# A change to a kernel

A Trainium2 kernel in raw Bass. Each change is traced through the code before it is run; then its result is given, and at the end why.

## The inputs

From the reference program:

~~~python
kernel_name = 'mk_decoder_postln_d1_seqx_r8_c645d6'
~~~

The reference program's inputs, by name, type and shape:

~~~text
x: float32 [32, 64, 256]
ctx_512: float32 [32, 64, 64]
L0_attn_w_q: float32 [256, 256]
L0_attn_w_k: float32 [256, 256]
L0_attn_w_v: float32 [256, 256]
L0_attn_w_o: float32 [256, 256]
L0_ffn_gate_w: float32 [8, 256]
L0_ffn_w1: float32 [8, 128, 256]
L0_ffn_w2: float32 [8, 256, 128]
L0_ffn_w3: float32 [8, 128, 256]
L0_ffn_ws1: float32 [128, 256]
L0_ffn_ws2: float32 [256, 128]
L0_ffn_ws3: float32 [128, 256]
~~~

## The kernel

This version passes the check below. Parts that the changes do not touch are left out, as marked.

~~~python
from contextlib import ExitStack
import concourse.bass as bass
import numpy as np
from concourse import mybir
F32 = mybir.dt.float32
F32R = mybir.dt.float32r
F16 = mybir.dt.float16
BF16 = mybir.dt.bfloat16
ALU = mybir.AluOpType
ACT = mybir.ActivationFunctionType
AX = mybir.AxisListType
RMAX = bass.bass_isa.ReduceOp.max
RADD = bass.bass_isa.ReduceOp.add
P = 128
SEQ = 64
HID = 256
KC = HID // P
NE = 8
NB = 5
SH = 16
SD = HID // SH
SP_ = SH // 2
XP = 16
XD = 8
EPS = 1e-5
QB = 127.0
MAGIC = 12582912.0
TINY = 1e-30
C_IDENT = 0
C_SELA = C_IDENT + P
C_SELB = C_SELA + SP_ * P
C_DUP = C_SELB + XP * P
C_COS = C_DUP + P
C_SIN = C_COS + SD
C_MASKA = C_SIN + SD
C_HALF = C_MASKA + 2
C_RANK = C_HALF + 2
C_END = C_RANK + NE
# ... lines 39 to 60 left out
    def __init__(self, base, shift=0):
        self.base, self.shift = base, shift
        self.later = not isinstance(base, int) or base > 0
def decoder_layer(nc, x, x_perm, ctx_in, wq, wk, wv, wo, gate, w1, w2, w3, ws1, ws2, ws3, const, out):
    ntiles = x.shape[0]
    with ExitStack() as stack:
        def sb(name, shape, dt=F32):
            return stack.enter_context(nc.sbuf_tensor(name, shape, dt))
        def bank(name):
            return stack.enter_context(nc.psum_tensor(name, [P, 512], F32))
        def sem(name):
            return stack.enter_context(nc.semaphore(name))
        rises = {}
        def sig(name, per=1):
            handle = sem(name)
            rises[name] = per
            return handle
        def at(t, handle, n):
            per = rises[handle.name]
            return t.base * per + (t.shift * per + n)
        cst = sb("cst", [P, C_END])
        ident = cst[:, C_IDENT:C_IDENT + P]
        ident16 = sb("ident16", [P, P], F16)
        identb = sb("identb", [P, P], BF16)
# ... lines 85 to 102 left out
        COLS = (2 * NE + 2) * P + NE
        w13 = sb("w13", [P, KC, COLS])
        w13h = sb("w13h", [P, KC, COLS], F32R)
        w13l = sb("w13l", [P, KC, COLS], F32R)
# ... lines 107 to 117 left out
        xq = sb("xq", [P, HID], BF16)
        xqT = sb("xqT", [P, KC, P], BF16)
# ... lines 120 to 126 left out
        ks = sb("ks", [P, SP_, 2, 2, SEQ], F16)
# ... lines 128 to 171 left out
        PA = [bank("PA0"), bank("PA1")]
        PB = [bank("PB0"), bank("PB1")]
        UP = [bank("UP0"), bank("UP1")]
        TR = bank("TR")
        ACC = bank("ACC")
        ld_att, ld_ffn, ld_cst = [sem(f"ld_att{k}") for k in range(4)], sem("ld_ffn"), sem("ld_cst")
        set_up = sem("set_up")
        cst16 = sem("cst16")
        wabs_ready, wsum_ready, wchain = sem("wabs_ready"), sem("wsum_ready"), sem("wchain")
        watt_ready, ffn_hi, ffn_lo = sem("watt_ready"), sem("ffn_hi"), sem("ffn_lo")
# ... lines 182 to 185 left out
        xqT_ps, xqT_ready = sig("xqT_ps"), sig("xqT_ready")
        rnd_ready, rnd2_ready = sig("rnd_ready"), sig("rnd2_ready")
        scales = sig("scales")
        qk_ps, rope_ready, rope_sum = sig("qk_ps", 2), sig("rope_ready", 2), sig("rope_sum")
        qk_hi, q_lo, k_lo = sig("qk_hi", 2), sig("q_lo"), sig("k_lo")
        v_ps, gvd_ready, v_ready = sig("v_ps"), sig("gvd_ready"), sig("v_ready")
        qs_ps, ks_ps, qs_ready = sig("qs_ps"), sig("ks_ps"), sig("qs_ready")
        ks_even, ks_odd = sig("ks_even"), sig("ks_odd")
        sA_ps, mA_done, mhA_ready, mpA_ready = sig("sA_ps", 2), sig("mA_done", 2), sig("mhA_ready"), sig("mpA_ready")
        mTA_ps, mTA_ready = sig("mTA_ps"), sig("mTA_ready")
        eA_ps, probsA_ready, oA_ps = sig("eA_ps", 2), sig("probsA_ready", 2), sig("oA_ps")
        rsA_ready, att_ready, quant2 = sig("rsA_ready"), sig("att_ready"), sig("quant2", 3)
        xq2_ready, xq2T_ps, xq2T_ready, wo_ps = sig("xq2_ready"), sig("xq2T_ps"), sig("xq2T_ready"), sig("wo_ps")
        resA_ready, bnA, varA_ready = sig("resA_ready"), sig("bnA"), sig("varA_ready")
# ... lines 200 to 203 left out
        vB_ready, x1_hi, x1_lo = sig("vB_ready"), sig("x1_hi"), sig("x1_lo")
# ... lines 205 to 209 left out
        bnB, varB_ready, epsB, powB, rstdB_ready, x2_ready = (sig("bnB"), sig("varB_ready"), sig("epsB"), sig("powB"), sig("rstdB_ready"),
                                                        sig("x2_ready"))
        xT_ps, xTh_ready, xTl_ready = sig("xT_ps"), sig("xTh_ready"), sig("xTl_ready")
# ... lines 213 to 215 left out
        hTh_ready, hTl_ready, down_ps = sig("hTh_ready", NB), sig("hTl_ready", NB), sig("down_ps", NB)
# ... lines 217 to 219 left out
        def settle(eng):
            if eng not in held:
                held[eng] = sem(f"held{len(held)}")
            eng.sem_inc(held[eng], 1)
        def chain(eng, t, handle):
            count = [0]
            def link(ins):
                count[0] += 1
                ins.then_inc(handle, 1)
                eng.wait_ge(handle, at(t, handle, count[0]))
            return link
        def twice(ap, n):
            return ap.rearrange("p (n o d) -> p n o d", n=n, o=1).broadcast_to([P, n, 2, 32])
        def each(ap, n, d):
            return ap.rearrange("p (n o) -> p n o", o=1).broadcast_to([P, n, d])
        def heads(ap, d):
            return ap.rearrange("p (h d) -> p h d", d=d)
        LEFT_HI, LEFT_LO = slice(0, 3, 2), slice(1, 4, 2)
        RIGHT_HI, RIGHT_LO = slice(0, 4, 3), slice(1, 3)
        def width(n):
            return P if n == 0 else 2 * P
        def run(eng, turn, after={}):
            def single(i):
                turn(*[Tile(i - k) if 0 <= i - k < ntiles else None for k in range(-1, 4)])
            for i in range(-1, 8):
                single(i)
                if i + 1 in after:
                    after[i + 1]()
            with eng.Fori(8, ntiles - 1) as i:
                turn(Tile(i, 1), Tile(i), Tile(i, -1), Tile(i, -2), Tile(i, -3))
            for i in range(ntiles - 1, ntiles + 3):
                single(i)
        def rows(dram, t):
            if isinstance(t.base, int):
                n = t.base + t.shift
                return dram[n:n + 1].rearrange("a p c -> (a p) c")
            return dram[bass.ds(t.base + t.shift, 1)].rearrange("a p c -> (a p) c")
        block = stack.enter_context(nc.Block())
        @block.sync
        def _(sp):
            sp.dma_start(cst[:], const).then_inc(ld_cst, 16)
            for n, w in enumerate((wq, wk, wv, wo)):
                sp.dma_start(watt[:, n], w).then_inc(ld_att[n], 16)
            def load_x(t):
                if t.later:
                    sp.wait_ge(rnd_ready, at(t, rnd_ready, 0))
                sp.dma_start(xin[:], rows(x, t)).then_inc(xin_ld, 16)
            def load_residual(t):
                if t.later:
                    sp.wait_ge(resA_ready, at(t, resA_ready, 0))
                sp.dma_start(xres[:], rows(x_perm, t)).then_inc(xres_ld, 16)
            def load_context(t):
                if t.later:
                    sp.wait_ge(c_ready, at(t, c_ready, 0))
                sp.dma_start(ctxt[:], rows(ctx_in, t)).then_inc(ctxt_ld, 16)
            def load_context_v(t):
                if t.later:
                    sp.wait_ge(vB_ready, at(t, vB_ready, 0))
                for half in range(2):
                    sp.dma_start(ctxd[half * SEQ:(half + 1) * SEQ],
                                 rows(ctx_in, t).rearrange("(b k) d -> k b d", b=2)).then_inc(ctxd_ld, 16)
            def store(t):
                sp.wait_ge(y_ready, at(t, y_ready, 1))
                sp.dma_start(rows(out, t), y[:]).then_inc(y_out, 16)
            load_x(Tile(0))
            load_residual(Tile(0))
            load_context(Tile(0))
            load_context_v(Tile(0))
            for kc in range(KC):
                view = w13[:, kc, 0:NE * 2 * P].rearrange("p (b m n) -> p b m n", b=NE // 2, m=2)
                for m, w in enumerate((w1, w3)):
                    sp.dma_start(view[:, :, m], w[kc].rearrange("p (b n) -> p b n", b=NE // 2)).then_inc(ld_ffn, 16)
                for m, w in enumerate((ws1, ws3)):
                    first = (2 * NE + m) * P
                    sp.dma_start(w13[:, kc, first:first + P], w[kc]).then_inc(ld_ffn, 16)
            sp.dma_start(w13[:, :, (2 * NE + 2) * P:], gate).then_inc(ld_ffn, 16)
            sp.dma_start(w2f[:, 0:NE], w2).then_inc(ld_ffn, 16)
            sp.dma_start(w2f[:, NE], ws2).then_inc(ld_ffn, 16)
            load_x(Tile(1))
            load_x(Tile(2))
            for n in (1, 2):
                load_context(Tile(n))
                load_residual(Tile(n))
                load_context_v(Tile(n))
                load_x(Tile(n + 2))
            with sp.Fori(3, ntiles - 2) as i:
                load_context(Tile(i))
                load_residual(Tile(i))
                store(Tile(i, -3))
                load_context_v(Tile(i))
                load_x(Tile(i, 2))
            for n in (ntiles - 2, ntiles - 1):
                load_context(Tile(n))
                load_residual(Tile(n))
                store(Tile(n - 3))
                load_context_v(Tile(n))
            for n in (3, 2, 1):
                store(Tile(ntiles - n))
            sp.wait_ge(y_out, 16 * ntiles)
        FFN_LOADS = 16 * (4 * KC + 3)
        @block.vector
        def _(dve):
            V = nc.vector
# ... lines 323 to 340 left out
            def wlink(ins):
                nonlocal links
                links += 1
                ins.then_inc(wchain, 1)
                dve.wait_ge(wchain, links)
# ... lines 346 to 348 left out
            def ternary(k):
                wlink(V.tensor_scalar(wround[:], watt[:, k].rearrange("p k n -> p (k n)"), winv[:, k:k + 1], MAGIC,
                                      ALU.mult, ALU.add))
                wlink(V.tensor_scalar(wround[:], wround[:], MAGIC, 1.0, ALU.subtract, ALU.min))
                wlink(V.tensor_scalar(dest[k], wround[:].rearrange("p (k n) -> p k n", k=KC), -1.0, None, ALU.max))
# ... lines 354 to 361 left out
            wlink(V.tensor_scalar(v_c[:], wscale[:, 2:3], 1.0 / QB, None, ALU.mult))
            V.tensor_scalar(o_c[:], wscale[:, 3:4], 1.0 / QB, None, ALU.mult).then_inc(watt_ready, 1)
            def ternary_v_o():
                ternary(2)
                ternary(3)
                dve.sem_inc(watt_ready, 1)
            def low_parts_w13(kc):
                dve.wait_ge(ffn_hi, kc + 1)
                V.tensor_tensor(w13l[:, kc], w13[:, kc], w13h[:, kc].bitcast(F32), ALU.subtract).then_inc(ffn_lo, 1)
            def sums(t, st, res, res_ready, bn):
                dve.wait_ge(res_ready, at(t, res_ready, 1))
                V.bn_stats(st[:, 0:6], res[:]).then_inc(bn, 1)
            def mean_variance(t, st, bn, var_ready):
                dve.wait_ge(bn, at(t, bn, 1))
                settle(dve)
                V.bn_aggr(st[:, 6:8], st[:, 0:6]).then_inc(var_ready, 1)
            def quantise(t):
                link = chain(dve, t, quant)
                dve.wait_ge(xin_ld, at(t, xin_ld, 16))
                link(V.tensor_reduce(ga[:, 0:1], xin[:], axis=AX.X, op=ALU.max, apply_absolute_value=True))
                if t.later:
                    dve.wait_ge(scales, at(t, scales, 0))
                V.tensor_scalar(ga[:, 1:2], ga[:, 0:1], EPS, None, ALU.add).then_inc(g_ready, 1)
                link(V.tensor_scalar(ga[:, 2:3], ga[:, 0:1], EPS, 1.0 / QB, ALU.add, ALU.mult))
                link(V.reciprocal(ga[:, 2:3], ga[:, 2:3]))
                if t.later:
                    dve.wait_ge(xq_ready, at(t, xq_ready, 0))
                V.tensor_scalar(rnd[:], xin[:], ga[:, 2:3], MAGIC, ALU.mult, ALU.add).then_inc(rnd_ready, 1)
# ... lines 390 to 396 left out
                                           in1=table.rearrange("p (o d) -> p o d", o=1).broadcast_to([P, 2 * SH, SD]),
                                           op0=ALU.mult, op1=ALU.mult).then_inc(rope_ready, 1)
            def mask_k(t):
                dve.wait_ge(ks_ps, at(t, ks_ps, 1))
                if t.later:
                    dve.wait_ge(eA_ps, at(t, eA_ps, 0))
                V.tensor_scalar(ks[:, :, :, 0].rearrange("p h b t -> p (h b) t"), heads(PA[1][:].bitcast(F16), SEQ),
                                cst[:, C_MASKA:C_MASKA + 1], None, ALU.mult).then_inc(ks_even, 1)
            def maxima_a(t):
                for k in range(2):
                    dve.wait_ge(sA_ps, at(t, sA_ps, k + 1))
                    V.tensor_reduce(mA[:, k * 8:k * 8 + 8], heads(PA[k][:], SEQ), axis=AX.X,
                                    op=ALU.max).then_inc(mA_done, 1)
            def high_maxima_a(t):
                dve.wait_ge(mA_done, at(t, mA_done, 2))
                if t.later:
                    dve.wait_ge(mTA_ps, at(t, mTA_ps, 0))
                V.tensor_copy(mpA[:, 0:SH], mA[:]).then_inc(mhA_ready, 1)
            def low_maxima_a(t):
                dve.wait_ge(mhA_ready, at(t, mhA_ready, 1))
                V.tensor_tensor(mpA[:, SH:2 * SH], mA[:], mpA[:, 0:SH], ALU.subtract).then_inc(mpA_ready, 1)
            def normalise_a(t):
                dve.wait_ge(oA_ps, at(t, oA_ps, 1))
# ... lines 420 to 447 left out
            def copy_context(t):
                dve.wait_ge(cs_ps, at(t, cs_ps, 1))
                if t.later:
                    dve.wait_ge(eB_ps, at(t, eB_ps, 0))
                V.tensor_copy(cs[:].rearrange("p c b h t -> p (c b h t)"), PB[1][:].bitcast(F16)).then_inc(cs_ready, 1)
            def maxima_b(t, ks_):
                for k in ks_:
                    dve.wait_ge(sB_ps, at(t, sB_ps, k + 1))
                    V.tensor_reduce(mB[:, k * 8:k * 8 + 8], heads(PB[k % 2][:], SEQ), axis=AX.X,
                                    op=ALU.max).then_inc(mB_done, 1)
            def high_maxima_b(t):
                dve.wait_ge(mB_done, at(t, mB_done, 4))
                if t.later:
                    dve.wait_ge(mTB_ps, at(t, mTB_ps, 0))
                V.tensor_copy(mpB[:, 0:2 * XP], mB[:]).then_inc(mhB_ready, 1)
            def low_maxima_b(t):
                dve.wait_ge(mhB_ready, at(t, mhB_ready, 1))
                V.tensor_tensor(mpB[:, 2 * XP:4 * XP], mB[:], mpB[:, 0:2 * XP], ALU.subtract).then_inc(mpB_ready, 1)
# ... lines 466 to 474 left out
            def x_low(t):
                dve.wait_ge(xTh_ready, at(t, xTh_ready, 1))
                V.tensor_tensor(xTl[:], TR[:, 0:HID].rearrange("p (k t) -> p k t", k=KC), xTh[:].bitcast(F32),
                                ALU.subtract).then_inc(xTl_ready, 1)
# ... lines 479 to 499 left out
            def gated(t, n):
                w, k = width(n), n % 2
                dve.wait_ge(th_ready, at(t, th_ready, n + 1))
                V.scalar_tensor_tensor(out=ug[:, k, 0:w], in0=th[:, k, 0:w], scalar=1.0, in1=UP[k][:, 0:w],
                                       op0=ALU.add, op1=ALU.mult).then_inc(u_ready, 1)
# ... lines 505 to 520 left out
            def h_low(t, n):
                w, k = width(n), n % 2
                dve.wait_ge(hTh_ready, at(t, hTh_ready, n + 1))
                V.tensor_tensor(hTl[:, k, 0:w], TR[:, 0:w], hTh[:, k, 0:w].bitcast(F32),
                                ALU.subtract).then_inc(hTl_ready, 1)
# ... lines 526 to 531 left out
            def turn(n, a, b, c, d):
# ... lines 533 to 592 left out
                    gated(c, 4)
                    times_up(c, 4)
                    h_low(c, 3)
                if n:
                    quantise(n)
            dve.wait_ge(ld_cst, 16)
            dve.wait_ge(cst16, 1)
            run(dve, turn, {0: ternary_v_o, 1: lambda: low_parts_w13(0), 2: lambda: low_parts_w13(1)})
        @block.scalar
        def _(act):
            S = nc.scalar
            act.wait_ge(ld_cst, 16)
            S.copy(ident16[:], ident)
            S.copy(identb[:], ident)
            S.copy(selA[:], cst[:, C_SELA:C_SELB])
            S.copy(selB[:], cst[:, C_SELB:C_DUP]).then_inc(cst16, 1)
            def high_parts():
                act.wait_ge(ld_ffn, FFN_LOADS)
                for kc in range(KC):
                    S.copy(w13h[:, kc], w13[:, kc]).then_inc(ffn_hi, 1)
                S.copy(w2h[:], w2f[:]).then_inc(ffn_hi, 1)
            def normalise(dst, res, st):
                return S.activation(dst, res, ACT.Identity, scale=st[:, 8:9], bias=st[:, 10:11])
            def round_x(t):
                act.wait_ge(rnd_ready, at(t, rnd_ready, 1))
                if t.later:
                    act.wait_ge(xqT_ps, at(t, xqT_ps, 0))
                S.activation(xq[:], rnd[:], ACT.Copy, bias=-MAGIC).then_inc(xq_ready, 1)
            def round_att(t):
                act.wait_ge(rnd2_ready, at(t, rnd2_ready, 1))
                if t.later:
                    act.wait_ge(xq2T_ps, at(t, xq2T_ps, 0))
                S.activation(xq2[:], rnd2[:], ACT.Copy, bias=-MAGIC).then_inc(xq2_ready, 1)
            def copy_xqT(t):
                act.wait_ge(xqT_ps, at(t, xqT_ps, 1))
                if t.later:
                    act.wait_ge(v_ps, at(t, v_ps, 0))
                S.copy(xqT[:], PA[0][:, 0:P].bitcast(BF16).rearrange("p (k t) -> p k t", k=KC)).then_inc(xqT_ready, 1)
            def qk_high(t):
                act.wait_ge(rope_sum, at(t, rope_sum, 1))
                if t.later:
                    act.wait_ge(ks_ps, at(t, ks_ps, 0))
                S.copy(qk_parts[:, 0:SP_, LEFT_HI], twice(rope[:, 0:HID], SP_)).then_inc(qk_hi, 1)
                S.copy(qk_parts[:, SP_:2 * SP_, RIGHT_HI], twice(rope[:, HID:2 * HID], SP_)).then_inc(qk_hi, 1)
            def v_heads(t):
                act.wait_ge(v_ps, at(t, v_ps, 1))
                S.copy(gvd[:], PA[1][:, 0:2]).then_inc(gvd_ready, 1)
                act.wait_ge(gvd_ready, at(t, gvd_ready, 1))
                if t.later:
# ... lines 642 to 647 left out
                last.then_inc(v_ready, 1)
            def copy_stacks_a(t):
                act.wait_ge(qs_ps, at(t, qs_ps, 1))
                if t.later:
                    act.wait_ge(eA_ps, at(t, eA_ps, 0))
                S.copy(qs[:], heads(PA[0][:].bitcast(F16), P)).then_inc(qs_ready, 1)
                act.wait_ge(ks_even, at(t, ks_even, 1))
                S.activation(ks[:, :, :, 1].rearrange("p h b t -> p (h b) t"), heads(PA[1][:].bitcast(F16), SEQ), ACT.Copy,
                             scale=cst[:, C_MASKA + 1:C_MASKA + 2]).then_inc(ks_odd, 1)
            def copy_maxima_a(t):
                act.wait_ge(mTA_ps, at(t, mTA_ps, 1))
                if t.later:
                    act.wait_ge(eA_ps, at(t, eA_ps, 0))
                S.copy(mTA[:], PA[0][:, 0:P // 2].bitcast(BF16)).then_inc(mTA_ready, 1)
            def exp_a(t):
                if t.later:
                    act.wait_ge(oA_ps, at(t, oA_ps, 0))
                for k in range(2):
                    act.wait_ge(eA_ps, at(t, eA_ps, k + 1))
                    S.activation(probsA[:, 4 * k:4 * k + 4].rearrange("p h t -> p (h t)"), PA[k][:], ACT.Exp,
                                 scale=ga[:, 5:6]).then_inc(probsA_ready, 1)
            def copy_xq2T(t):
                act.wait_ge(xq2T_ps, at(t, xq2T_ps, 1))
                if t.later:
                    act.wait_ge(wo_ps, at(t, wo_ps, 0))
                S.copy(xq2T[:], TR[:, 0:P].bitcast(BF16).rearrange("p (k t) -> p k t", k=KC)).then_inc(xq2T_ready, 1)
            def norm_a(t):
                act.wait_ge(rstdA_ready, at(t, rstdA_ready, 1))
# ... lines 676 to 681 left out
            def copy_stacks_b(t):
                act.wait_ge(xs_ps, at(t, xs_ps, 1))
                if t.later:
                    act.wait_ge(eB_ps, at(t, eB_ps, 0))
                S.copy(xs[:], heads(PB[0][:].bitcast(F16), P)).then_inc(xs_ready, 1)
            def copy_maxima_b(t):
                act.wait_ge(mTB_ps, at(t, mTB_ps, 1))
                if t.later:
                    act.wait_ge(eB_ps, at(t, eB_ps, 0))
                S.copy(mTB[:], PB[0][:, 0:P // 2].bitcast(BF16)).then_inc(mTB_ready, 1)
# ... lines 692 to 698 left out
            def x_high(t):
                act.wait_ge(xT_ps, at(t, xT_ps, 1))
                if t.later:
                    act.wait_ge(up_ps, at(t, up_ps, 0))
                S.copy(xTh[:], TR[:, 0:HID].rearrange("p (k t) -> p k t", k=KC)).then_inc(xTh_ready, 1)
# ... lines 704 to 709 left out
            def norm_c(t):
                act.wait_ge(rstdC_ready, at(t, rstdC_ready, 1))
                if t.later:
                    act.wait_ge(y_out, at(t, y_out, 0))
                normalise(y[:], resC[:], stC).then_inc(y_ready, 1)
            def gate_tanh(t):
                act.wait_ge(up_ps, at(t, up_ps, 1))
                if t.later:
                    act.wait_ge(s_ready, at(t, s_ready, 0))
                S.activation(tanh_g[:], UP[0][:, 2 * P:2 * P + NE], ACT.Tanh, scale=0.5).then_inc(gate_th, 1)
# ... lines 720 to 737 left out
            def turn(n, a, b, c, d):
                if a:
                    copy_xqT(a)
                if d:
                    h_high(d, 4)
                if a:
                    v_heads(a)
                    qk_high(a)
                if b:
                    copy_xq2T(b)
                if c:
                    norm_b(c)
                    x_high(c)
                if b:
                    norm_a(b)
                if a:
                    copy_stacks_a(a)
                if c:
                    gate_tanh(c)
                    tanh_up(c, 0)
                if b:
                    copy_stacks_b(b)
                if d:
                    norm_c(d)
                if c:
                    tanh_up(c, 1)
                    h_high(c, 0)
                    tanh_up(c, 2)
                if a:
                    copy_maxima_a(a)
                if c:
                    h_high(c, 1)
                if a:
                    exp_a(a)
                if c:
                    tanh_up(c, 3)
                if b:
                    copy_maxima_b(b)
                if c:
                    h_high(c, 2)
                if b:
                    exp_b(b, (0, 1))
                if c:
                    tanh_up(c, 4)
                    h_high(c, 3)
                if b:
                    exp_b(b, (2, 3))
                if a:
                    round_att(a)
                if n:
                    round_x(n)
            run(act, turn, {1: high_parts})
        @block.gpsimd
        def _(pool):
            G = nc.gpsimd
            pool.wait_ge(wabs_ready, 4)
            G.partition_all_reduce(wsum[:], wabs[:], P, RADD).then_inc(wsum_ready, 1)
            pool.wait_ge(wsum_ready, 1)
            pool.wait_ge(set_up, 2)
            def low_parts_w2(experts):
                pool.wait_ge(ffn_hi, KC + 1)
                G.tensor_tensor(w2l[:, experts], w2f[:, experts], w2h[:, experts].bitcast(F32), ALU.subtract).then_inc(w2_lo, 1)
            def rstd(t, var_ready, st, eps_added, powered, rstd_ready):
                pool.wait_ge(var_ready, at(t, var_ready, 1))
                settle(pool)
                G.tensor_scalar(st[:, 9:10], st[:, 6:7], -1.0, None, ALU.mult)
                G.tensor_scalar(st[:, 7:8], st[:, 7:8], EPS, None, ALU.add).then_inc(eps_added, 1)
                pool.wait_ge(eps_added, at(t, eps_added, 1))
                G.tensor_tensor(st[:, 8:9], st[:, 7:8], neghalf[:], ALU.pow).then_inc(powered, 1)
                pool.wait_ge(powered, at(t, powered, 1))
                G.tensor_tensor(st[:, 10:11], st[:, 9:10], st[:, 8:9], ALU.mult).then_inc(rstd_ready, 1)
            def largest_g(t):
                pool.wait_ge(g_ready, at(t, g_ready, 1))
                if t.later:
                    pool.wait_ge(scales, at(t, scales, 0))
                settle(pool)
                G.partition_all_reduce(gall[:], ga[:, 1:2], P, RMAX).then_inc(gall_ready, 1)
                pool.wait_ge(gall_ready, at(t, gall_ready, 1))
# ... lines 816 to 832 left out
            def q_low(t):
                pool.wait_ge(qk_hi, at(t, qk_hi, 1))
                G.tensor_tensor(qk_parts[:, 0:SP_, LEFT_LO], twice(rope[:, 0:HID], SP_), qk_parts[:, 0:SP_, LEFT_HI],
                                ALU.subtract).then_inc(q_lo, 1)
            def k_low(t):
                pool.wait_ge(qk_hi, at(t, qk_hi, 2))
                G.tensor_tensor(qk_parts[:, SP_:2 * SP_, RIGHT_LO], twice(rope[:, HID:2 * HID], SP_),
                                qk_parts[:, SP_:2 * SP_, RIGHT_HI], ALU.subtract).then_inc(k_lo, 1)
# ... lines 841 to 880 left out
            def x1_low(t):
                pool.wait_ge(x1_hi, at(t, x1_hi, 1))
                G.tensor_tensor(x_parts[:, :, LEFT_LO], twice(x1[:], 8), x_parts[:, :, LEFT_HI],
                                ALU.subtract).then_inc(x1_lo, 1)
# ... lines 885 to 889 left out
            def turn(n, a, b, c, d):
                if a:
                    token_scales(a)
                    add_rope(a)
                if c:
                    residual_b(c)
                if a:
                    q_low(a)
                    k_low(a)
                if b:
                    context_parts(b)
                if c:
                    rstd(c, varB_ready, stB, epsB, powB, rstdB_ready)
                if b:
                    rstd(b, varA_ready, stA, epsA, powA, rstdA_ready)
                    x1_low(b)
                    context_v(b)
                if d:
                    rstd(d, varC_ready, stC, epsC, powC, rstdC_ready)
                if a:
                    largest_c(a)
                if n:
                    largest_g(n)
            pool.wait_ge(watt_ready, 1)
            run(pool, turn, {1: lambda: low_parts_w2(slice(0, NE // 2)), 2: lambda: low_parts_w2(slice(NE // 2, NE + 1))})
        @block.tensor
        def _(pe):
            T = nc.tensor
            pe.wait_ge(cst16, 1)
            pe.wait_ge(set_up, 2)
            pe.wait_ge(watt_ready, 1)
            def transpose_xq(t):
                pe.wait_ge(xq_ready, at(t, xq_ready, 1))
                if t.later:
                    pe.wait_ge(att_ready, at(t, att_ready, 0))
                for k in range(KC):
                    last = T.transpose(PA[0][:, 0:P].bitcast(BF16)[:, k * P:(k + 1) * P], xq[:, k * P:(k + 1) * P], identb[:])
                last.then_inc(xqT_ps, 1)
            def project_qk(t):
                pe.wait_ge(xqT_ready, at(t, xqT_ready, 1))
                for n, w in enumerate((wqk, wqk_rot)):
                    for k in range(KC):
                        last = T.matmul(PA[n][:], xqT[:, k], w[:, k], start=(k == 0), stop=(k == KC - 1))
                    last.then_inc(qk_ps, 1)
            def project_v(t):
                pe.wait_ge(rope_ready, at(t, rope_ready, 2))
                for b in range(2):
                    for h in range(2):
                        for k in range(KC):
                            T.matmul(PA[0][h * SEQ:(h + 1) * SEQ, b * P:(b + 1) * P], xqT[:, k, b * SEQ:(b + 1) * SEQ],
                                     wv_t[:, k].rearrange("p (h two d) -> p h two d", two=2, d=SD)[:, :, h],
                                     start=(k == 0), stop=(k == KC - 1))
                pe.wait_ge(scales, at(t, scales, 1))
                T.matmul(PA[1][:, 0:2], dup, gv[:], start=True, stop=True).then_inc(v_ps, 1)
            def stack_a(t):
                pe.wait_ge(q_lo, at(t, q_lo, 1))
                pe.wait_ge(k_lo, at(t, k_lo, 1))
                pe.wait_ge(v_ready, at(t, v_ready, 1))
                for pair in range(SP_):
                    last = T.transpose(PA[1][:].bitcast(F16)[:, pair * P:(pair + 1) * P],
                                       qk_parts[:, SP_ + pair].rearrange("p a d -> p (a d)"), ident16[:])
                last.then_inc(ks_ps, 1)
                for pair in range(SP_):
                    last = T.transpose(PA[0][:].bitcast(F16)[:, pair * P:(pair + 1) * P],
                                       qk_parts[:, pair].rearrange("p a d -> p (a d)"), ident16[:])
                last.then_inc(qs_ps, 1)
            def scores_a(t):
                pe.wait_ge(qs_ready, at(t, qs_ready, 1))
                pe.wait_ge(ks_odd, at(t, ks_odd, 1))
                for pair in range(SP_):
                    for b in range(2):
                        first = pair % 4 * P
                        last = T.matmul(PA[pair // 4][b * SEQ:(b + 1) * SEQ, first:first + P],
                                        qs[:, pair, b * SEQ:(b + 1) * SEQ], ks[:, pair, b].rearrange("p h t -> p (h t)"),
                                        start=True, stop=True)
                    if pair % 4 == 3:
                        last.then_inc(sA_ps, 1)
            def transpose_maxima_a(t):
                pe.wait_ge(mpA_ready, at(t, mpA_ready, 1))
                T.transpose(PA[0][:, 0:P // 2].bitcast(BF16), mpA[:], identb[:]).then_inc(mTA_ps, 1)
            def exponents_a(t):
                pe.wait_ge(mTA_ready, at(t, mTA_ready, 1))
                for pair in range(SP_):
                    first = pair % 4 * P
                    T.matmul(PA[pair // 4][:, first:first + P], selA[:, pair * P:(pair + 1) * P], mTA[:],
                             start=True, stop=False)
                    for b in range(2):
                        last = T.matmul(PA[pair // 4][:, first + b * SEQ:first + (b + 1) * SEQ],
                                        ks[:, pair, b].rearrange("p h t -> p (h t)"), qs[:, pair, b * SEQ:(b + 1) * SEQ],
                                        start=False, stop=(b == 1))
                    if pair % 4 == 3:
                        last.then_inc(eA_ps, 1)
            def attend_a(t):
                pe.wait_ge(probsA_ready, at(t, probsA_ready, 2))
                for pair in range(SP_):
                    first = pair * 2 * (SD + 1)
                    for b in range(2):
                        last = T.matmul(PA[0][b * SEQ:(b + 1) * SEQ, first:first + 2 * (SD + 1)],
                                        probsA[:, pair, b * SEQ:(b + 1) * SEQ],
                                        vA[:, b, pair].rearrange("p h d -> p (h d)"), start=True, stop=True)
                last.then_inc(oA_ps, 1)
            def transpose_xq2(t, older):
                pe.wait_ge(xq2_ready, at(t, xq2_ready, 1))
                if older:
                    pe.wait_ge(hTl_ready, at(older, hTl_ready, NB))
                for k in range(KC):
                    last = T.transpose(TR[:, 0:P].bitcast(BF16)[:, k * P:(k + 1) * P], xq2[:, k * P:(k + 1) * P], identb[:])
                last.then_inc(xq2T_ps, 1)
            def project_out(t):
                pe.wait_ge(xq2T_ready, at(t, xq2T_ready, 1))
                for k in range(KC):
                    last = T.matmul(TR[:, 0:HID], xq2T[:, k], wo_t[:, k], start=(k == 0), stop=(k == KC - 1))
                last.then_inc(wo_ps, 1)
            def stack_context(t):
                pe.wait_ge(c_ready, at(t, c_ready, 1))
                if t.later:
                    pe.wait_ge(probsB_ready, at(t, probsB_ready, 0))
# ... lines 1007 to 1020 left out
            def scores_b(t, banks):
                if 0 in banks:
                    pe.wait_ge(xs_ready, at(t, xs_ready, 1))
                    pe.wait_ge(cs_ready, at(t, cs_ready, 1))
                for n in banks:
                    if n >= 2:
                        pe.wait_ge(mB_done, at(t, mB_done, n - 1))
                    for cg in (2 * n, 2 * n + 1):
                        first = cg % 2 * 4 * SEQ
                        for b in range(2):
                            last = T.matmul(PB[n % 2][b * SEQ:(b + 1) * SEQ, first:first + 4 * SEQ],
                                            xs[:, cg, b * SEQ:(b + 1) * SEQ], cs[:, cg // 4, b].rearrange("p h t -> p (h t)"),
                                            start=True, stop=True)
                    last.then_inc(sB_ps, 1)
            def transpose_maxima_b(t):
                pe.wait_ge(mpB_ready, at(t, mpB_ready, 1))
                T.transpose(PB[0][:, 0:P // 2].bitcast(BF16), mpB[:], identb[:]).then_inc(mTB_ps, 1)
            def exponents_b(t, banks):
                if 0 in banks:
                    pe.wait_ge(mTB_ready, at(t, mTB_ready, 1))
                for n in banks:
                    if n >= 2:
                        pe.wait_ge(probsB_ready, at(t, probsB_ready, n - 1))
                    for hp in range(4 * n, 4 * n + 4):
                        c, cg, half = hp // 8, hp // 2, hp % 2
                        first = hp % 4 * P
                        T.matmul(PB[n % 2][:, first:first + P], selB[:, hp * P:(hp + 1) * P], mTB[:], start=True, stop=False)
                        for b in range(2):
                            last = T.matmul(PB[n % 2][:, first + b * SEQ:first + (b + 1) * SEQ],
                                            cs[:, c, b, 2 * half:2 * half + 2].rearrange("p h t -> p (h t)"),
                                            xs[:, cg, b * SEQ:(b + 1) * SEQ], start=False, stop=(b == 1))
                    last.then_inc(eB_ps, 1)
            def attend_b(t):
                pe.wait_ge(probsB_ready, at(t, probsB_ready, 4))
                pe.wait_ge(vB_ready, at(t, vB_ready, 1))
                for hp in range(XP):
                    first = hp * 2 * (XD + 1)
                    for b in range(2):
                        last = T.matmul(PB[0][b * SEQ:(b + 1) * SEQ, first:first + 2 * (XD + 1)],
                                        probsB[:, hp, b * SEQ:(b + 1) * SEQ],
                                        vB[:, b, hp // 8 * 2 + hp % 2].rearrange("p h d -> p (h d)"),
                                        start=True, stop=True)
                last.then_inc(oB_ps, 1)
            parts = [(a, w, k) for a, w in ((xTh, 0), (xTl, 0), (xTh, 1)) for k in range(KC)]
            def transpose_x2(t, younger, older):
                pe.wait_ge(x2_ready, at(t, x2_ready, 1))
                if younger:
                    pe.wait_ge(resA_ready, at(younger, resA_ready, 1))
                elif older:
                    pe.wait_ge(hTl_ready, at(older, hTl_ready, NB))
                for k in range(KC):
                    last = T.transpose(TR[:, k * P:(k + 1) * P], x2[:, k * P:(k + 1) * P], ident)
                last.then_inc(xT_ps, 1)
            def up(t, m):
                first, w_ = (4 * (m - 1) * P, 4 * P) if m else (2 * NE * P, 2 * P + NE)
                if m == 0:
                    pe.wait_ge(ffn_lo, KC)
                    pe.wait_ge(xTl_ready, at(t, xTl_ready, 1))
                if t.later or m >= 2:
                    pe.wait_ge(h_ready, at(t, h_ready, max(m - 1, 0)))
                for n, (a, w, k) in enumerate(parts):
                    last = T.matmul(UP[m % 2][:, 0:w_], a[:, k], (w13h, w13l)[w][:, k, first:first + w_],
                                    start=(n == 0), stop=(n == 5))
                last.then_inc(up_ps, 1)
            def transpose_h(t, m):
                pe.wait_ge(h_ready, at(t, h_ready, m + 1))
                if m:
                    pe.wait_ge(hTl_ready, at(t, hTl_ready, m))
                for e in range(width(m) // P):
                    last = T.transpose(TR[:, e * P:(e + 1) * P], hh[:, m % 2, e * P:(e + 1) * P], ident)
                last.then_inc(hT_ps, 1)
            def down(t, m):
                pe.wait_ge(hTl_ready, at(t, hTl_ready, m + 1))
                if m == 0:
                    pe.wait_ge(w2_lo, 2)
                if m == 0 and t.later:
                    pe.wait_ge(resC_ready, at(t, resC_ready, 0))
                for e in range(width(m) // P):
                    ex = 2 * (m - 1) + e if m else NE
                    for n, (a, w) in enumerate(((hTh, w2h), (hTl, w2h), (hTh, w2l))):
                        last = T.matmul(ACC[:, 0:HID], a[:, m % 2, e * P:(e + 1) * P], w[:, ex],
                                        start=(m == 0 and n == 0), stop=(m == NB - 1 and e == 1 and n == 2))
                last.then_inc(down_ps, 1)
            def turn(n, a, b, c, d):
                if a:
                    transpose_xq(a)
                if d:
                    down(d, 3)
                if a:
                    project_qk(a)
                if d:
                    transpose_h(d, 4)
                if c:
                    attend_b(c)
                if d:
                    down(d, 4)
                if a:
                    project_v(a)
                if b:
                    transpose_xq2(b, d)
                    project_out(b)
                if c:
                    transpose_x2(c, b, d)
                if a:
                    stack_a(a)
                if c:
                    up(c, 0)
                    up(c, 1)
                if b:
                    stack_context(b)
                    stack_x1(b)
                if a:
                    scores_a(a)
                if c:
                    transpose_h(c, 0)
                if b:
                    scores_b(b, (0, 1))
                if c:
                    down(c, 0)
                    up(c, 2)
                if a:
                    transpose_maxima_a(a)
                if b:
                    scores_b(b, (2, 3))
                if c:
                    transpose_h(c, 1)
                if a:
                    exponents_a(a)
                if c:
                    down(c, 1)
                    up(c, 3)
                if b:
                    transpose_maxima_b(b)
                if c:
                    transpose_h(c, 2)
                if a:
                    attend_a(a)
                if b:
                    exponents_b(b, (0, 1))
                if c:
                    down(c, 2)
                    up(c, 4)
                    transpose_h(c, 3)
                if b:
                    exponents_b(b, (2, 3))
            def weights_v_o():
                pe.wait_ge(watt_ready, 2)
            run(pe, turn, {0: weights_v_o})
def kernel(x, ctx_512, L0_attn_w_q, L0_attn_w_k, L0_attn_w_v, L0_attn_w_o, L0_ffn_gate_w, L0_ffn_w1, L0_ffn_w2,
# ... lines 1170 to 1172 left out
    def chunks(w):
        w = np.asarray(w)
        return w.T.reshape(KC, P, w.shape[0]).transpose(1, 0, 2)
    def experts(w):
        w = np.asarray(w)
        return w.transpose(2, 0, 1).reshape(KC, P, -1)
# ... lines 1179 to 1195 left out
    args = [nc.dram_tensor(k, v.shape, mybir.dt.from_np(v.dtype), kind="ExternalInput").ap() for k, v in arrays.items()]
    shape = arrays["x"].shape
    out = nc.dram_tensor("out", shape, F32, kind="ExternalOutput").ap()
# ... lines 1199 to 1202 left out
~~~

## The check

Each version is built for the chip and then run in the instruction-level simulator with its race detector on. The run must end, and the outputs must be finite and agree with the reference within bounds. A version can fail by a data race, a semaphore race, a deadlock, NaN or inf, wrong values, a read of memory that it has not written, or a refusal by the build. The simulator fills memory that was never written with NaN and refuses most reads of bytes that still belong to an earlier tile. The race detector takes semaphore waits and drains, with what follows from them, as order. Queue order serves between TensorE's matmuls and transposes, except in the row-tile case below; on another engine it does not order a compute instruction's write after an earlier compute instruction's read, whatever the distance. It also counts as data races, when nothing orders them, two engines on one PSUM bank and 32-partition quadrant, reads included; two matmuls from different row tiles of one tiling mode into one bank and quadrant; and two Pool instructions in which different Q7 cores both read or both write the same 16 partitions, the cores being counted from each operand's start partition. A wait on an engine's compute instruction covers its earlier compute instructions. Most reads of SBUF or PSUM bytes last written under another tensor's name are refused, padding included.

## Change 1, to the kernel above

~~~diff
--- before.py
+++ after.py
@@ -190,7 +190,7 @@
         qk_hi, q_lo, k_lo = sig("qk_hi", 2), sig("q_lo"), sig("k_lo")
         v_ps, gvd_ready, v_ready = sig("v_ps"), sig("gvd_ready"), sig("v_ready")
         qs_ps, ks_ps, qs_ready = sig("qs_ps"), sig("ks_ps"), sig("qs_ready")
-        ks_even, ks_odd = sig("ks_even"), sig("ks_odd")
+        ks_ready = sig("ks_ready")
         sA_ps, mA_done, mhA_ready, mpA_ready = sig("sA_ps", 2), sig("mA_done", 2), sig("mhA_ready"), sig("mpA_ready")
         mTA_ps, mTA_ready = sig("mTA_ps"), sig("mTA_ready")
         eA_ps, probsA_ready, oA_ps = sig("eA_ps", 2), sig("probsA_ready", 2), sig("oA_ps")
@@ -243,8 +243,9 @@
                 turn(*[Tile(i - k) if 0 <= i - k < ntiles else None for k in range(-1, 4)])
             for i in range(-1, 8):
                 single(i)
-                if i + 1 in after:
-                    after[i + 1]()
+                if i == -1:
+                    for k in sorted(after):
+                        after[k]()
             with eng.Fori(8, ntiles - 1) as i:
                 turn(Tile(i, 1), Tile(i), Tile(i, -1), Tile(i, -2), Tile(i, -3))
             for i in range(ntiles - 1, ntiles + 3):
@@ -257,9 +258,9 @@
         block = stack.enter_context(nc.Block())
         @block.sync
         def _(sp):
-            sp.dma_start(cst[:], const).then_inc(ld_cst, 16)
             for n, w in enumerate((wq, wk, wv, wo)):
                 sp.dma_start(watt[:, n], w).then_inc(ld_att[n], 16)
+            sp.dma_start(cst[:], const).then_inc(ld_cst, 16)
             def load_x(t):
                 if t.later:
                     sp.wait_ge(rnd_ready, at(t, rnd_ready, 0))
@@ -365,9 +366,10 @@
                 ternary(2)
                 ternary(3)
                 dve.sem_inc(watt_ready, 1)
-            def low_parts_w13(kc):
-                dve.wait_ge(ffn_hi, kc + 1)
-                V.tensor_tensor(w13l[:, kc], w13[:, kc], w13h[:, kc].bitcast(F32), ALU.subtract).then_inc(ffn_lo, 1)
+            def low_parts_w13():
+                for kc in range(KC):
+                    dve.wait_ge(ffn_hi, kc + 1)
+                    V.tensor_tensor(w13l[:, kc], w13[:, kc], w13h[:, kc].bitcast(F32), ALU.subtract).then_inc(ffn_lo, 1)
             def sums(t, st, res, res_ready, bn):
                 dve.wait_ge(res_ready, at(t, res_ready, 1))
                 V.bn_stats(st[:, 0:6], res[:]).then_inc(bn, 1)
@@ -400,8 +402,10 @@
                 dve.wait_ge(ks_ps, at(t, ks_ps, 1))
                 if t.later:
                     dve.wait_ge(eA_ps, at(t, eA_ps, 0))
-                V.tensor_scalar(ks[:, :, :, 0].rearrange("p h b t -> p (h b) t"), heads(PA[1][:].bitcast(F16), SEQ),
-                                cst[:, C_MASKA:C_MASKA + 1], None, ALU.mult).then_inc(ks_even, 1)
+                for h in range(2):
+                    last = V.tensor_scalar(ks[:, :, :, h].rearrange("p h b t -> p (h b) t"), heads(PA[1][:].bitcast(F16), SEQ),
+                                           cst[:, C_MASKA + h:C_MASKA + h + 1], None, ALU.mult)
+                last.then_inc(ks_ready, 1)
             def maxima_a(t):
                 for k in range(2):
                     dve.wait_ge(sA_ps, at(t, sA_ps, k + 1))
@@ -596,8 +600,7 @@
                 if n:
                     quantise(n)
             dve.wait_ge(ld_cst, 16)
-            dve.wait_ge(cst16, 1)
-            run(dve, turn, {0: ternary_v_o, 1: lambda: low_parts_w13(0), 2: lambda: low_parts_w13(1)})
+            run(dve, turn, {0: ternary_v_o, 1: low_parts_w13})
         @block.scalar
         def _(act):
             S = nc.scalar
@@ -606,10 +609,11 @@
             S.copy(identb[:], ident)
             S.copy(selA[:], cst[:, C_SELA:C_SELB])
             S.copy(selB[:], cst[:, C_SELB:C_DUP]).then_inc(cst16, 1)
-            def high_parts():
+            def high_parts_w13():
                 act.wait_ge(ld_ffn, FFN_LOADS)
                 for kc in range(KC):
                     S.copy(w13h[:, kc], w13[:, kc]).then_inc(ffn_hi, 1)
+            def high_parts_w2():
                 S.copy(w2h[:], w2f[:]).then_inc(ffn_hi, 1)
             def normalise(dst, res, st):
                 return S.activation(dst, res, ACT.Identity, scale=st[:, 8:9], bias=st[:, 10:11])
@@ -627,7 +631,7 @@
                 act.wait_ge(xqT_ps, at(t, xqT_ps, 1))
                 if t.later:
                     act.wait_ge(v_ps, at(t, v_ps, 0))
-                S.copy(xqT[:], PA[0][:, 0:P].bitcast(BF16).rearrange("p (k t) -> p k t", k=KC)).then_inc(xqT_ready, 1)
+                S.copy(xqT[:], TR[:, 0:P].bitcast(BF16).rearrange("p (k t) -> p k t", k=KC)).then_inc(xqT_ready, 1)
             def qk_high(t):
                 act.wait_ge(rope_sum, at(t, rope_sum, 1))
                 if t.later:
@@ -651,9 +655,6 @@
                 if t.later:
                     act.wait_ge(eA_ps, at(t, eA_ps, 0))
                 S.copy(qs[:], heads(PA[0][:].bitcast(F16), P)).then_inc(qs_ready, 1)
-                act.wait_ge(ks_even, at(t, ks_even, 1))
-                S.activation(ks[:, :, :, 1].rearrange("p h b t -> p (h b) t"), heads(PA[1][:].bitcast(F16), SEQ), ACT.Copy,
-                             scale=cst[:, C_MASKA + 1:C_MASKA + 2]).then_inc(ks_odd, 1)
             def copy_maxima_a(t):
                 act.wait_ge(mTA_ps, at(t, mTA_ps, 1))
                 if t.later:
@@ -786,7 +787,7 @@
                     round_att(a)
                 if n:
                     round_x(n)
-            run(act, turn, {1: high_parts})
+            run(act, turn, {1: high_parts_w13, 2: high_parts_w2})
         @block.gpsimd
         def _(pool):
             G = nc.gpsimd
@@ -911,22 +912,27 @@
                 if n:
                     largest_g(n)
             pool.wait_ge(watt_ready, 1)
-            run(pool, turn, {1: lambda: low_parts_w2(slice(0, NE // 2)), 2: lambda: low_parts_w2(slice(NE // 2, NE + 1))})
+            run(pool, turn, {2: lambda: low_parts_w2(slice(0, NE // 2)), 3: lambda: low_parts_w2(slice(NE // 2, NE + 1))})
         @block.tensor
         def _(pe):
             T = nc.tensor
             pe.wait_ge(cst16, 1)
             pe.wait_ge(set_up, 2)
             pe.wait_ge(watt_ready, 1)
-            def transpose_xq(t):
+            def reader(*readers):
+                return next((r for r in readers if r[1]), None)
+            def transpose_xq(t, last_reader):
                 pe.wait_ge(xq_ready, at(t, xq_ready, 1))
-                if t.later:
-                    pe.wait_ge(att_ready, at(t, att_ready, 0))
+                if last_reader:
+                    handle, tile, n = last_reader
+                    pe.wait_ge(handle, at(tile, handle, n))
                 for k in range(KC):
-                    last = T.transpose(PA[0][:, 0:P].bitcast(BF16)[:, k * P:(k + 1) * P], xq[:, k * P:(k + 1) * P], identb[:])
+                    last = T.transpose(TR[:, 0:P].bitcast(BF16)[:, k * P:(k + 1) * P], xq[:, k * P:(k + 1) * P], identb[:])
                 last.then_inc(xqT_ps, 1)
             def project_qk(t):
                 pe.wait_ge(xqT_ready, at(t, xqT_ready, 1))
+                if t.later:
+                    pe.wait_ge(att_ready, at(t, att_ready, 0))
                 for n, w in enumerate((wqk, wqk_rot)):
                     for k in range(KC):
                         last = T.matmul(PA[n][:], xqT[:, k], w[:, k], start=(k == 0), stop=(k == KC - 1))
@@ -955,7 +961,7 @@
                 last.then_inc(qs_ps, 1)
             def scores_a(t):
                 pe.wait_ge(qs_ready, at(t, qs_ready, 1))
-                pe.wait_ge(ks_odd, at(t, ks_odd, 1))
+                pe.wait_ge(ks_ready, at(t, ks_ready, 1))
                 for pair in range(SP_):
                     for b in range(2):
                         first = pair % 4 * P
@@ -988,15 +994,19 @@
                                         probsA[:, pair, b * SEQ:(b + 1) * SEQ],
                                         vA[:, b, pair].rearrange("p h d -> p (h d)"), start=True, stop=True)
                 last.then_inc(oA_ps, 1)
-            def transpose_xq2(t, older):
+            def transpose_xq2(t, last_reader):
                 pe.wait_ge(xq2_ready, at(t, xq2_ready, 1))
-                if older:
-                    pe.wait_ge(hTl_ready, at(older, hTl_ready, NB))
+                if last_reader:
+                    handle, tile, n = last_reader
+                    pe.wait_ge(handle, at(tile, handle, n))
                 for k in range(KC):
                     last = T.transpose(TR[:, 0:P].bitcast(BF16)[:, k * P:(k + 1) * P], xq2[:, k * P:(k + 1) * P], identb[:])
                 last.then_inc(xq2T_ps, 1)
-            def project_out(t):
+            def project_out(t, last_reader):
                 pe.wait_ge(xq2T_ready, at(t, xq2T_ready, 1))
+                if last_reader:
+                    handle, tile, n = last_reader
+                    pe.wait_ge(handle, at(tile, handle, n))
                 for k in range(KC):
                     last = T.matmul(TR[:, 0:HID], xq2T[:, k], wo_t[:, k], start=(k == 0), stop=(k == KC - 1))
                 last.then_inc(wo_ps, 1)
@@ -1062,12 +1072,11 @@
                                         start=True, stop=True)
                 last.then_inc(oB_ps, 1)
             parts = [(a, w, k) for a, w in ((xTh, 0), (xTl, 0), (xTh, 1)) for k in range(KC)]
-            def transpose_x2(t, younger, older):
+            def transpose_x2(t, last_reader):
                 pe.wait_ge(x2_ready, at(t, x2_ready, 1))
-                if younger:
-                    pe.wait_ge(resA_ready, at(younger, resA_ready, 1))
-                elif older:
-                    pe.wait_ge(hTl_ready, at(older, hTl_ready, NB))
+                if last_reader:
+                    handle, tile, n = last_reader
+                    pe.wait_ge(handle, at(tile, handle, n))
                 for k in range(KC):
                     last = T.transpose(TR[:, k * P:(k + 1) * P], x2[:, k * P:(k + 1) * P], ident)
                 last.then_inc(xT_ps, 1)
@@ -1082,10 +1091,11 @@
                     last = T.matmul(UP[m % 2][:, 0:w_], a[:, k], (w13h, w13l)[w][:, k, first:first + w_],
                                     start=(n == 0), stop=(n == 5))
                 last.then_inc(up_ps, 1)
-            def transpose_h(t, m):
+            def transpose_h(t, m, last_reader):
                 pe.wait_ge(h_ready, at(t, h_ready, m + 1))
-                if m:
-                    pe.wait_ge(hTl_ready, at(t, hTl_ready, m))
+                if last_reader:
+                    handle, tile, n = last_reader
+                    pe.wait_ge(handle, at(tile, handle, n))
                 for e in range(width(m) // P):
                     last = T.transpose(TR[:, e * P:(e + 1) * P], hh[:, m % 2, e * P:(e + 1) * P], ident)
                 last.then_inc(hT_ps, 1)
@@ -1103,13 +1113,13 @@
                 last.then_inc(down_ps, 1)
             def turn(n, a, b, c, d):
                 if a:
-                    transpose_xq(a)
+                    transpose_xq(a, reader((hTl_ready, d, 4), (resA_ready, c, 1), (xqT_ready, b, 1)))
                 if d:
                     down(d, 3)
                 if a:
                     project_qk(a)
                 if d:
-                    transpose_h(d, 4)
+                    transpose_h(d, 4, reader((xqT_ready, a, 1), (hTl_ready, d, 4)))
                 if c:
                     attend_b(c)
                 if d:
@@ -1117,10 +1127,10 @@
                 if a:
                     project_v(a)
                 if b:
-                    transpose_xq2(b, d)
-                    project_out(b)
-                if c:
-                    transpose_x2(c, b, d)
+                    transpose_xq2(b, reader((hTl_ready, d, 5), (xqT_ready, a, 1), (resA_ready, c, 1), (xqT_ready, b, 1)))
+                    project_out(b, reader((xq2T_ready, b, 1)))
+                if c:
+                    transpose_x2(c, reader((resA_ready, b, 1), (hTl_ready, d, 5), (xqT_ready, a, 1), (resA_ready, c, 1)))
                 if a:
                     stack_a(a)
                 if c:
@@ -1132,7 +1142,7 @@
                 if a:
                     scores_a(a)
                 if c:
-                    transpose_h(c, 0)
+                    transpose_h(c, 0, reader((xTl_ready, c, 1)))
                 if b:
                     scores_b(b, (0, 1))
                 if c:
@@ -1143,7 +1153,7 @@
                 if b:
                     scores_b(b, (2, 3))
                 if c:
-                    transpose_h(c, 1)
+                    transpose_h(c, 1, reader((hTl_ready, c, 1)))
                 if a:
                     exponents_a(a)
                 if c:
@@ -1152,7 +1162,7 @@
                 if b:
                     transpose_maxima_b(b)
                 if c:
-                    transpose_h(c, 2)
+                    transpose_h(c, 2, reader((hTl_ready, c, 2)))
                 if a:
                     attend_a(a)
                 if b:
@@ -1160,7 +1170,7 @@
                 if c:
                     down(c, 2)
                     up(c, 4)
-                    transpose_h(c, 3)
+                    transpose_h(c, 3, reader((hTl_ready, c, 3)))
                 if b:
                     exponents_b(b, (2, 3))
             def weights_v_o():
~~~

### Trace

1. Hunks in order.
   - `ks_even`, `ks_odd` become one `ks_ready`.
   - `run` calls every `after` hook following turn -1.
   - The `cst` load moves behind the four `watt` loads.
   - `low_parts_w13` loops over kc.
   - `mask_k` writes both halves of `ks` from PA[1].
   - DVE drops `dve.wait_ge(cst16, 1)`.
   - `high_parts` splits in two.
   - `copy_xqT` reads TR instead of PA[0], and `copy_stacks_a` loses its `ks` write.
   - Pool hook keys become 2 and 3.
   - On PE, `transpose_xq` writes TR, the `att_ready` wait moves to `project_qk`, `scores_a` waits on `ks_ready`, and TR writers take a `last_reader`.

2. `ks` first. DVE waits `ks_ps` at t+1, then for later tiles `eA_ps` at 2t. `eA_ps` rises by 2 per tile, so 2t means both increments of tile t-1. The readers of `ks` are `scores_a` and `exponents_a`, and the last `eA_ps` increment follows both on PE. The overwrite is therefore ordered.
   The two writes go to `ks[:, :, :, 0]` and `ks[:, :, :, 1]`, which are disjoint. The scalar columns C_MASKA and C_MASKA+1 exist (C_HALF is C_MASKA+2), and `cst` is covered by `dve.wait_ge(ld_cst, 16)`. One PSUM tensor input, fp32 pointer scalar and F16 SBUF output match the form that the h=0 instruction already had.

3. Does `scores_a` see both halves? `last.then_inc(ks_ready, 1)` sits on the h=1 instruction, and a wait on a compute instruction covers the engine's earlier compute ones. `ks_ready` at t+1 therefore covers both, and also both reads of PA[1] before `scores_a` writes PA[1]. ACT now touches only PA[0] in `copy_stacks_a`, and PE writes PA[0] while DVE reads PA[1], which are different banks. `qs_ready` closes the PA[0] side.

4. What went with the ACT block? Its wait on `ks_even` gave ACT an order after DVE. Later printed ACT work has its own waits: `copy_maxima_a` on `mTA_ps`, `exp_a` on `eA_ps`. `qk_high` for the next tile rewrites `qk_parts` behind `ks_ps` and ACT's own earlier `qs_ps` wait, which remains in `copy_stacks_a`. No printed wait on the old names survives. The DVE `turn` body is partly left out, so the place of `mask_k` in it cannot be quoted; it already served `scores_a` through `ks_even` and the ACT wait on it.

5. Hooks at start-up: can the four engines lock up?
   - SP issues its first loads with Tile(0), which is not `later`, then all FFN loads with no wait, so `ld_ffn` reaches FFN_LOADS = 16*(4*2+3) = 176.
   - ACT runs `round_x(0)`, needing DVE's `rnd_ready`, then `w13h` (ffn_hi 1, 2) and `w2h` (ffn_hi 3).
   - DVE runs `quantise(0)`, then `ternary_v_o` (watt_ready 2), then waits ffn_hi 1 and 2 and raises `ffn_lo` to 2.
   - Pool runs `largest_g(0)`, then twice waits ffn_hi 3, raising `w2_lo` to 2.
   - PE waits watt_ready 2.

   DVE reaches `quantise(0)` before it waits on ACT, so no cycle appears. Sorted keys keep `w13` ahead of `w2`, so the counts mean what the waits assume. `up` still waits `ffn_lo` KC and `down` waits `w2_lo` 2. The two Pool subtracts start at partition 0, so each core stays on its own 16 partitions.

6. Removed `cst16` wait and moved `cst` load. `cst16` guards ident16, identb, selA and selB, whose printed readers are on PE, and PE keeps `pe.wait_ge(cst16, 1)`. The `cst` and `watt` loads have separate semaphores, so issue order carries no meaning. Part of DVE's constants is left out; the printed readers of `cst` on DVE stand behind `ld_cst`.

7. PA[0] and PA[1] at the new tile. `transpose_xq` no longer touches PA[0], so `project_qk` becomes the tile's first PA writer. It waits `att_ready` at t, the full count for tile t-1, before either bank is written. That is the same threshold that stood earlier in the same queue. PA[1]'s earlier reader, `exp_a` k=1, is behind `attend_a`'s wait on `probsA_ready` 2.

8. TR, turns by hand. PE writing TR with nothing to order it after an ACT or DVE read of it is a bank conflict, so each writer needs the previous content's last reader.
   - Turn 0: a=0 only, reader None; TR has no earlier reader.
   - Turn 1: a=1, b=0: `transpose_xq` waits xqT_ready for tile 0, count 1. `transpose_xq2(b)` has no d, so it waits xqT_ready for tile 1, count 2. `project_out` waits xq2T_ready.
   - Turn 2: a=2, b=1, c=0: the last TR content was `project_out(0)`; the wait is resA_ready for tile 0, as required. `transpose_xq2` picks xqT_ready of a; `transpose_x2(0)` picks resA_ready of b.
   - Turn 3: d=0: the last content was `transpose_h(c,3)` of tile 0; the wait is hTl_ready at 0*5+4 = 4.

   A full middle turn: xq(a) after hTl(d,4); h(d,4) after xqT(a); xq2(b) after hTl(d,5); out(b) after xq2T(b); x2(c) after resA(b); h(c,0) after xTl(c); h(c,1..3) after hTl 1..3. Each names the content directly before it.

9. Does each named event cover both readers where there are two? `x_low` waits `xTh_ready` and `h_low` waits `hTh_ready` before reading TR, so xTl and hTl follow ACT's read too. The body of `h_high` is left out; its signal is the one `h_low` waits on. `resA_ready` is the same guard the earlier text used for `project_out`.

10. Epilogue. Turn ntiles has no a: `transpose_h(d,4)` falls back to hTl(d,4), right because h(c,3) of the turn before was last. Turn ntiles+1 has no b: `transpose_x2` picks hTl(d,5). Turn ntiles+2 holds only d and waits hTl(d,4). All correct.

11. New waits as a deadlock? `transpose_h(d,4)` needs `copy_xqT(a)`, ACT's first act in the turn, ahead of `h_high(d,4)`; that needs `xqT_ps` and `v_ps` of the tile before, both already issued by PE. `transpose_xq` needs hTl(d,4), whose `h_low(c,3)` precedes `quantise(n)` on DVE in the turn before. No cycle. Accumulation on TR is safe as well: the `project_out` pair runs back to back, with no transpose between.

12. Weighing: nothing printed breaks. The riskiest new access is the `transpose_xq` write of TR, which must not meet DVE's `h_low` read; `reader((hTl_ready, d, 4), (resA_ready, c, 1), (xqT_ready, b, 1))` closes it in start-up, loop and tail. The forecast is a pass, with the residual doubt in the left-out DVE turn.

Verdict before the run: it passes the check (chance of passing: 90 in 100).

### Result

The version passed the check.

## Why change 1 passed

A near version failed with a data race:

~~~text
PsumBankConflict: PSUM bank conflict (core 0): PE WRITE(TR) and the earlier DVE READ(TR) both use PSUM bank 6, partitions 0-31, and nothing orders them: the earlier instruction is DVE instruction #101 and engine PE is only synchronized with DVE instructions through #100.
[cut]
~~~

From that version to this one:

~~~diff
--- before.py
+++ after.py
@@ -244,6 +244,7 @@
             for i in range(-1, 8):
                 single(i)
-                if i + 1 in after:
-                    after[i + 1]()
+                if i == -1:
+                    for k in sorted(after):
+                        after[k]()
             with eng.Fori(8, ntiles - 1) as i:
                 turn(Tile(i, 1), Tile(i), Tile(i, -1), Tile(i, -2), Tile(i, -3))
@@ -1113,5 +1114,5 @@
             def turn(n, a, b, c, d):
                 if a:
-                    transpose_xq(a, None)
+                    transpose_xq(a, reader((hTl_ready, d, 4), (resA_ready, c, 1), (xqT_ready, b, 1)))
                 if d:
                     down(d, 3)
@@ -1119,5 +1120,5 @@
                     project_qk(a)
                 if d:
-                    transpose_h(d, 4, None)
+                    transpose_h(d, 4, reader((xqT_ready, a, 1), (hTl_ready, d, 4)))
                 if c:
                     attend_b(c)
@@ -1127,8 +1128,8 @@
                     project_v(a)
                 if b:
-                    transpose_xq2(b, None)
-                    project_out(b, None)
-                if c:
-                    transpose_x2(c, None)
+                    transpose_xq2(b, reader((hTl_ready, d, 5), (xqT_ready, a, 1), (resA_ready, c, 1), (xqT_ready, b, 1)))
+                    project_out(b, reader((xq2T_ready, b, 1)))
+                if c:
+                    transpose_x2(c, reader((resA_ready, b, 1), (hTl_ready, d, 5), (xqT_ready, a, 1), (resA_ready, c, 1)))
                 if a:
                     stack_a(a)
@@ -1142,5 +1143,5 @@
                     scores_a(a)
                 if c:
-                    transpose_h(c, 0, None)
+                    transpose_h(c, 0, reader((xTl_ready, c, 1)))
                 if b:
                     scores_b(b, (0, 1))
@@ -1153,5 +1154,5 @@
                     scores_b(b, (2, 3))
                 if c:
-                    transpose_h(c, 1, None)
+                    transpose_h(c, 1, reader((hTl_ready, c, 1)))
                 if a:
                     exponents_a(a)
@@ -1162,5 +1163,5 @@
                     transpose_maxima_b(b)
                 if c:
-                    transpose_h(c, 2, None)
+                    transpose_h(c, 2, reader((hTl_ready, c, 2)))
                 if a:
                     attend_a(a)
@@ -1170,5 +1171,5 @@
                     down(c, 2)
                     up(c, 4)
-                    transpose_h(c, 3, None)
+                    transpose_h(c, 3, reader((hTl_ready, c, 3)))
                 if b:
                     exponents_b(b, (2, 3))
~~~

The change could most easily have broken at TR. The x-transpose now shares that one bank with `project_out`, `transpose_x2` and `transpose_h`, while ACT and DVE read it. PE may write TR again only after the previous content's last reader has finished.

The passing version gives each writer that reader. For example, `transpose_xq(a, reader((hTl_ready, d, 4), (resA_ready, c, 1), (xqT_ready, b, 1)))` names `h_low(c, 3)` of the turn before, seen as d, once the pipeline is full. `transpose_xq2` and `project_out` follow in the same way.

The near version passes `None` at every such call, so `if last_reader:` skips the wait. Its message reports "PE WRITE(TR) and the earlier DVE READ(TR)" on bank 6, with PE synchronised only through DVE instruction #100 while the read is #101. The message does not name which writer, but the printed waits leave one candidate. Earlier in the PE queue, `up(c, 0)` waits on `xTl_ready` and each `down` waits on `hTl_ready`, so the reads by `x_low` and `h_low` are covered even with `None`, but for the one by `h_low(c, 3)` before `transpose_xq`. `transpose_xq` waits on `xq_ready`, which follows DVE's `quantise` at the end of the turn before. By elimination the writer is `transpose_x2(c, None)` after the residual read of `project_out(b)`, whose lines are left out. The `run` hunk also differs, but it adds or removes no TR wait.

The deciding rule is the check's and the PSUM page's: two engines on one bank and 32-partition quadrant must be ordered, reads included. The page measures it as a real `PSUM_COLLISION` on trn2.

The trace in hindsight. The forecast was right. Step 8 decided it, with step 9 covering the second reader and step 10 the tail: the TR writers were walked through start-up, the full turn and the tail, and recounting gives the same readers (hTl_ready at 0*5+4 = 4 for tile 0 in turn 3).

Step 12 misplaces the risk. The `transpose_xq` write already follows `h_low(c, 3)` through `xq_ready`, `rnd_ready` and the order of `quantise(n)` on DVE; the TR wait that no other printed wait repeats is `resA_ready` of `b` in `transpose_x2`, which the kernel before the change had too.

Steps 4, 9 and 12 rest partly on left-out lines: the DVE `turn` body, `h_high` and the residual step. Step 11's DVE order rests on the printed end of `turn`, where `h_low(c, 3)` precedes `quantise(n)`. The pass settles the doubt about the left-out DVE turn for this simulator only; a chip run was not run.

To carry over. When a change moves a transpose into a PSUM bank that other steps share, list that bank's writers in queue order for start-up, full and tail turns, and check that each waits on the last reader of the content just before it.
